# A change to a kernel

A Trainium2 kernel in raw Bass. Each change is traced through the code before it is run; then its result is given, and at the end why.

## The inputs

From the reference program:

~~~python
kernel_name = 'mk_macaron_d1_jaxref_r8_ab15b7'
~~~

The reference program's inputs, by name, type and shape:

~~~text
L0_attn_x: float32 [32, 256, 128]
L0_attn_Wqkv: float32 [384, 128]
L0_attn_bqkv: float32 [384]
L0_attn_Wout: float32 [128, 128]
L0_attn_bout: float32 [128]
L0_attn_proj: float32 [16, 8, 64]
L0_ffn_W1: float32 [128, 512]
L0_ffn_b1: float32 [512]
L0_ffn_W2: float32 [512, 128]
L0_ffn_b2: float32 [128]
L0_ffn_ln_gamma: float32 [128]
L0_ffn_ln_beta: float32 [128]
L0_ffn_Wr: float32 [128, 8]
L0_ffn_br: float32 [8]
~~~

## The kernel

This version passes the check below. Parts that the changes do not touch are left out, as marked.

~~~python
import math
from contextlib import ExitStack
import concourse.bass as bass
from concourse import mybir
F32 = mybir.dt.float32
F16 = mybir.dt.float16
F32R = mybir.dt.float32r
I32 = mybir.dt.int32
ALU = mybir.AluOpType
ACT = mybir.ActivationFunctionType
AX_X = mybir.AxisListType.X
P = 128
# ... lines 13 to 15 left out
SCALE, SPARSITY = 0.8, 0.1
class Steps:
    def __init__(self, eng, sem, before):
        self.eng, self.sem, self.before, self.n = eng, sem, before, 0
    def __call__(self, ins):
# ... lines 21 to 26 stand in the diff
    FF = W1.shape[1]
    E = Wr.shape[1]
    G = B * S // P
    SUB = 4
    T = SUB * P
    NT = G // SUB
    NSEQ = T // S
    FC = FF // P
# ... lines 35 to 37 left out
    HG = 4
    GROUPS = H // HG
    STEPS = COMBOS // 2
    BATCHES = GROUPS * NSEQ
    AW_BUFS = 4 * HG
    COPIES = P // (HG * D)
# ... lines 44 to 46 left out
    x_dram = x_in.rearrange("b (g p) c -> p (b g) c", p=P)
    out_dram = out.rearrange("b (g p) c -> p (b g) c", p=P)
    with ExitStack() as ctx:
        def sb(name, shape, dt=F32):
            return ctx.enter_context(nc.sbuf_tensor(name, shape, dt))
        def bank(name):
            return ctx.enter_context(nc.psum_tensor(name, [P, 512], F32))
        def sem(name):
            return ctx.enter_context(nc.semaphore(name))
# ... lines 56 to 58 left out
        w1 = [sb("w1_clean", [P, FC, P]), sb("w1_perturbed", [P, FC, P])]
        w2 = [sb("w2_clean", [P, FC, P]), sb("w2_perturbed", [P, FC, P])]
        b1c = [sb("b1_clean", [P, FC]), sb("b1_perturbed", [P, FC])]
        b2c = [sb("b2_clean", [P, 1]), sb("b2_perturbed", [P, 1])]
# ... lines 63 to 76 left out
        wqk_l = sb("wqk_l", [P, 2, C], F32R)
        proj_parts = sb("proj_parts", [P, H * M], F32R)
        w1h = [sb("w1h_clean", [P, FC, P], F32R), sb("w1h_perturbed", [P, FC, P], F32R)]
        w1l = [sb("w1l_clean", [P, FC, P], F32R), sb("w1l_perturbed", [P, FC, P], F32R)]
# ... lines 81 to 85 left out
        mag = [sb("abs_w1", [P, FF]), sb("abs_w2", [P, FF])]
        ab1 = sb("abs_b1", [P, FC])
        ab2 = sb("abs_b2", [P, 1])
        ab1_row = sb("abs_b1_row", [P, FF])
        ab2_row = sb("abs_b2_row", [P, C])
        below = [sb(f"below{g}", [P, 2, FF], F16) for g in range(2)]
        mask_top = sb("mask_top", [P, FF])
        mask_bot = sb("mask_bot", [P, FF])
        compared = sb("compared", [P, 2, FC + 1, FF], F16)
        ones16 = sb("ones16", [P, P], F16)
# ... lines 96 to 101 stand in the diff
        n_less = sb("n_less", [P, FC + 1])
        n_more = sb("n_more", [P, FC + 1])
        bn6 = sb("bn6", [P, SUB, 6])
        mv = sb("mean_var", [P, SUB, 2])
# ... lines 106 to 108 left out
        spare = sb("spare", [P, 1])
        gelu_warm = sb("gelu_warm", [P, 1])
        rstd = sb("rstd", [P, SUB])
        ratio = sb("ratio", [P, SUB])
        rstd2 = sb("rstd2", [P, SUB])
        xn = sb("xn", [P, SUB, C])
        xnT = sb("xnT", [P, T])
        xnTh = sb("xnTh", [P, T], F32R)
        xnTl = sb("xnTl", [P, T], F32R)
        v_aug = sb("v_aug", [P, SUB, H, VW])
        z_all = sb("z_all", [P, G, E])
        zmax_all = sb("zmax_all", [P, G])
        ez_all = sb("ez_all", [P, G, E])
# ... lines 122 to 143 left out
        rden = sb("rden", [P, SUB, HG])
        ctxn = sb("ctxn", [P, SUB, C])
        ctxnT = sb("ctxnT", [P, T])
        bk = [bank(f"bank{i}") for i in range(8)]
        X_BANK = bk[7]
        CNT_BANK = [bk[4], bk[5]]
        TOT = 4
# ... lines 151 to 157 left out
        C_BANK = bk[5]
        T_BANK = bk[6]
        w1_loaded = sem("w1_loaded")
        w2_loaded = sem("w2_loaded")
# ... lines 162 to 167 stand in the diff
        const_ready = sem("const_ready")
        setup_step = sem("setup_step")
        setup_psum = sem("setup_psum")
        setup_copied = sem("setup_copied")
        search_step = sem("search_step")
# ... lines 173 to 175 left out
        tot_ready = sem("tot_ready")
# ... lines 177 to 181 left out
        weights_ready = sem("weights_ready")
        stats_step = sem("stats_step")
        stats_ready = sem("stats_ready")
        norm_step = sem("norm_step")
        rstd_ready = sem("rstd_ready")
        xn_ready = sem("xn_ready")
        xnT_psum = sem("xnT_psum")
        xnT_ready = sem("xnT_ready")
        xnTh_step = sem("xnTh_step")
        xnT_split = sem("xnT_split")
        w1h_ready = sem("w1h_ready")
        w1h_p_ready = sem("w1h_p_ready")
# ... lines 194 to 196 left out
        b_ready = sem("b_ready")
# ... lines 198 to 211 left out
        bias_step = sem("bias_step")
        ez_ready = sem("ez_ready")
        prob_step = sem("prob_step")
        hid_psum = sem("hid_psum")
# ... lines 216 to 219 left out
        y_added = sem("y_added")
# ... lines 221 to 234 left out
        ctxn_ready = sem("ctxn_ready")
        ctxnT_psum = sem("ctxnT_psum")
        ctxnT_ready = sem("ctxnT_ready")
        attn_psum = sem("attn_psum")
# ... lines 239 to 246 stand in the diff
            sp.dma_start(w1[0][:, :, :], W1.rearrange("h (c f) -> h c f", c=FC)).then_inc(w1_loaded, 16)
            sp.dma_start(w2[0][:, :, :], W2.rearrange("(c f) h -> f c h", c=FC)).then_inc(w2_loaded, 16)
            sp.dma_start(wqkv_sb[:, :, :], Wqkv.rearrange("(a o) c -> o a c", a=3)).then_inc(w_loaded, 16)
# ... lines 250 to 262 stand in the diff
                for g in range(GROUPS):
                    if not first:
                        sp.wait_ge(feat_psum, 2 * PAIRS * (i - 1) + 4 * (g + 1))
                    for c in range(COPIES):
                        sp.dma_start(qk_stack[c * HG * D:(c + 1) * HG * D, :, g, :].bitcast(F32),
                                     qk_part[c % 2][g * HG * D:(g + 1) * HG * D, :, :].bitcast(F32)).then_inc(stacked[g], 16)
            stack(0, True)
            with sp.Fori(1, NT) as i:
                stack(i, False)
            with sp.Fori(0, NT) as i:
                sp.wait_ge(y_added, 2 * (i + NT) + 3)
                sp.dma_start(out_dram[:, bass.ds(i * SUB, SUB), :], x[:, bass.ds(i * SUB, SUB), :]).then_inc(stored, 16)
            sp.wait_ge(stored, 16 * NT)
        @block.scalar
        def _(act):
            column = lambda v: v.rearrange("(f a) -> f a", a=1)
            row = lambda v, n: v.rearrange("(a c) -> a c", a=1).to_broadcast([P, n])
            for c in range(FC):
                act.dma_start(b1c[0][:, c:c + 1], column(b1[c * P:(c + 1) * P])).then_inc(b_loaded, 16)
            act.dma_start(b2c[0][:, :], column(b2)).then_inc(b_loaded, 16)
            act.dma_start(ab1_row[:, :], row(b1, FF)).then_inc(b_loaded, 16)
            act.dma_start(ab2_row[:, :], row(b2, C)).then_inc(b_loaded, 16)
            for a in range(2):
                act.dma_start(bqk_sb[:, a:a + 1], column(bqkv[a * C:(a + 1) * C])).then_inc(cols_loaded, 16)
            act.dma_start(gamma_sb[:, :], column(gamma)).then_inc(cols_loaded, 16)
            act.dma_start(beta_sb[:, :], column(beta)).then_inc(cols_loaded, 16)
            act.dma_start(bv_rows[:, :], row(bqkv[2 * C:3 * C], C)).then_inc(cols_loaded, 16)
            act.dma_start(bout_rows[:, :], row(bout, C)).then_inc(cols_loaded, 16)
            act.dma_start(br_rows[:, :], row(br, E)).then_inc(cols_loaded, 16)
            def xnT_copy(n):
                act.wait_ge(xnT_psum, n + 1)
                nc.scalar.copy(xnT[:, :], X_BANK[:, :]).then_inc(xnT_ready, 1)
            def ffn_body(t, n):
                for k in range(K2):
# ... lines 297 to 299 left out
                    act.wait_ge(hid_psum, K2 * t + k + 1)
                    if k >= 4:
                        act.wait_ge(hid_used, K2 * t + k - 3)
                    nc.scalar.activation(hid[k % 4][:, :], H_BANK[k % 3][:, :], ACT.Gelu_apprx_tanh,
                                         bias=b1c[e][:, c:c + 1]).then_inc(hid_ready, 1)
                    if k == 1:
                        act.wait_ge(logT_psum, t + 1)
                        nc.scalar.copy(logT[:, :], L_BANK[:, 0:P]).then_inc(logT_ready, 1)
                    if k == 5:
                        act.wait_ge(hid_used, K2 * t + FC)
                        nc.scalar.activation(yT[0][:, :], Y_BANK[0][:, :], ACT.Identity,
                                             bias=b2c[0][:, 0:1]).then_inc(y_ready, 1)
                act.wait_ge(hid_used, K2 * (t + 1))
                nc.scalar.activation(yT[1][:, :], Y_BANK[1][:, :], ACT.Identity,
                                     bias=b2c[1][:, 0:1]).then_inc(y_ready, 1)
            def cnt_copy(b, g):
                act.wait_ge(cnt_psum, 2 * b + g + 1)
                nc.scalar.copy(cnt[g][:, :], CNT_BANK[g][:, 0:2]).then_inc(cnt_ready, 1)
            def ytok_keep(t):
                act.wait_ge(ytok_psum, t + 1)
                nc.scalar.copy(ytok_all[:, bass.ds(t, 1), :, :], TOK_BANK[:, :]).then_inc(ytok_kept, 1)
            def gelu(e, q, k):
                act.wait_ge(hid_psum, q + k + 1)
                if e == 1 or not isinstance(q, int):
                    act.wait_ge(hid_used, q + k - 3)
                nc.scalar.activation(hid[k][:, :], H_BANK[k % (3 if e else 2)][:, :], ACT.Gelu_apprx_tanh,
                                     bias=b1c[e][:, k:k + 1]).then_inc(hid_ready, 1)
            def clean_body(t, first, last):
                gelu(0, FC * t, 0)
                gelu(0, FC * t, 1)
                act.wait_ge(logT_psum, t + 1)
                nc.scalar.copy(logT[:, :], L_BANK[:, 0:P]).then_inc(logT_ready, 1)
                if not last:
                    cnt_copy(2 * t + 1, 0)
                if not first:
                    ytok_keep(t - 1)
                gelu(0, FC * t, 2)
                act.wait_ge(z_psum, t + 1)
                nc.scalar.copy(z_all[:, bass.ds(t * SUB, SUB), :],
                               L_BANK[:, P:2 * P].rearrange("p (g w) -> p g w", g=SUB)[:, :, 0:E]).then_inc(z_raw_ready, 1)
                if not last:
                    cnt_copy(2 * t + 1, 1)
# ... lines 342 to 347 stand in the diff
                act.wait_ge(hid_used, FC * (t + 1))
                nc.scalar.activation(yT[0][:, :], Y_BANK[0][:, :], ACT.Identity, bias=b2c[0][:, 0:1]).then_inc(y_ready, 1)
            def perturbed_body(t, last):
                for k in range(FC):
                    gelu(1, FC * (t + NT), k)
                if last:
# ... lines 354 to 356 left out
                nc.scalar.activation(yT[1][:, :], Y_BANK[1][:, :], ACT.Identity, bias=b2c[1][:, 0:1]).then_inc(y_ready, 1)
            def features(i, p):
                for a, (src, dst) in enumerate(((Q_BANK, qf), (KEY_BANK, kf))):
# ... lines 360 to 363 left out
            def qk_high(i, a):
                act.wait_ge(qk_psum, 2 * i + a + 1)
                if not (isinstance(i, int) and i == 0):
                    for g in range(GROUPS):
                        act.wait_ge(stacked[g], 16 * COPIES * i)
                nc.scalar.activation(qk_part[0][:, a, :], X_BANK[:, :], ACT.Identity,
                                     bias=bqk_sb[:, a:a + 1]).then_inc(qk_high_ready, 1)
            def ctx_copy(i, g):
                act.wait_ge(aw_used, BATCHES * i + NSEQ * (g + 1))
                nc.scalar.copy(ctxT[g % 2][:, :], C_BANK[:, :]).then_inc(ctxT_ready, 1)
            def ctxn_copy(i):
                act.wait_ge(ctxnT_psum, i + 1)
                nc.scalar.copy(ctxnT[:, :], T_BANK[:, :]).then_inc(ctxnT_ready, 1)
            def attn_body(i, n, first, last):
                for p in range(1, PAIRS):
                    features(i, p)
                    if p == 2 and not first:
# ... lines 381 to 385 left out
                    if p in (5, 6) and not last:
                        qk_high(i + 1, p - 5)
                if not last:
                    features(i + 1, 0)
# ... lines 390 to 395 stand in the diff
            nc.scalar.copy(wout_t[:, :], bk[0][:, P:2 * P]).then_inc(setup_copied, 1)
            qk_cols = bk[0][:, 2 * P:4 * P].rearrange("p (a o) -> p a o", a=2)
            nc.scalar.copy(wqk_h[:, :, :], qk_cols).then_inc(setup_copied, 1)
            nc.scalar.copy(wqk_t[:, :, :], qk_cols).then_inc(setup_copied, 1)
            for g in range(2):
                cnt_copy(0, g)
            clean_body(0, True, False)
            with act.Fori(1, NT - 1) as i:
                clean_body(i, False, False)
            clean_body(NT - 1, False, True)
            ytok_keep(NT - 1)
            act.wait_ge(b_ready, 1)
            with act.Fori(0, NT - 1) as i:
                perturbed_body(i, False)
            perturbed_body(NT - 1, True)
            act.wait_ge(cols_loaded, 16 * N_COLS)
# ... lines 412 to 415 left out
            with act.Fori(1, NT - 1) as i:
# ... lines 417 to 419 left out
            with act.Fori(0, NT) as i:
                ffn_body(i + NT, i + 2 * NT)
        @block.gpsimd
        def _(pool):
            nc.gpsimd.memset(proj_copies[:, :], 0.0).then_inc(proj_zeroed, 1)
            nc.gpsimd.memset(ident[:, :], 0.0).then_inc(const_step, 1)
            nc.gpsimd.memset(causal[:, :], 1.0).then_inc(const_step, 1)
            nc.gpsimd.memset(v_aug[:, :, :, :], 0.0).then_inc(const_step, 1)
            nc.gpsimd.memset(wr_g[:, :], 0.0).then_inc(const_step, 1)
            nc.gpsimd.memset(minus_half[:, :], -0.5).then_inc(const_step, 1)
# ... lines 430 to 436 stand in the diff
                nc.gpsimd.affine_select(out=causal[:, lo:lo + P], in_=causal[:, lo:lo + P], compare_op=ALU.is_ge,
# ... lines 438 to 444 stand in the diff
                nc.gpsimd.memset(bits[:, b:b + 1], 1 << (BITS - 1 - b))
                last = nc.gpsimd.memset(bits_f[:, b:b + 1], float(1 << (BITS - 1 - b)))
            last.then_inc(bits_ready, 1)
            def rstd_pow(n):
                pool.wait_ge(stats_ready, n + 1)
                step = Steps(pool, norm_step, 1 * n)
                step(nc.gpsimd.tensor_tensor(var_eps[:, :], mv[:, :, 1], eps_tile[:, :], ALU.add))
                nc.gpsimd.tensor_tensor(rstd[:, :], var_eps[:, :], minus_half[:, :], ALU.pow).then_inc(rstd_ready, 1)
            def second_norm(t, n, dst):
                pool.wait_ge(rstd_ready, n + 1)
                step = Steps(pool, ratio_step, 3 * t)
                step(nc.gpsimd.tensor_tensor(ratio[:, :], mv[:, :, 1], rstd[:, :], ALU.mult))
                step(nc.gpsimd.tensor_tensor(ratio[:, :], ratio[:, :], rstd[:, :], ALU.mult))
# ... lines 458 to 464 left out
            def attn_body(i, n):
                pool.wait_ge(xn_ready, n + 1)
# ... lines 467 to 472 left out
            nc.gpsimd.tensor_copy(w1h[0][:, :, :], w1[0][:, :, :]).then_inc(w1h_ready, 1)
            pool.wait_ge(w1h_ready, 1)
            nc.gpsimd.tensor_tensor(w1l[0][:, :, :], w1[0][:, :, :], w1h[0][:, :, :].bitcast(F32),
                                    ALU.subtract).then_inc(clean_ready, 1)
            pool.wait_ge(cols_loaded, 16 * N_COLS)
# ... lines 478 to 480 left out
            nc.gpsimd.tensor_tensor(proj_parts[low, :], proj_copies[low, :], proj_parts[low, :].bitcast(F32),
                                    ALU.subtract).then_inc(feat_w_ready, 1)
            pool.wait_ge(feat_w_ready, 1)
            pool.wait_ge(setup_copied, 4)
            nc.gpsimd.tensor_tensor(wqk_l[:, :, :], wqk_t[:, :, :], wqk_h[:, :, :].bitcast(F32),
                                    ALU.subtract).then_inc(feat_w_ready, 1)
            def keep_xnT(t):
                pool.wait_ge(xnT_ready, t + 1)
                nc.gpsimd.tensor_copy(xnT_all[:, bass.ds(t, 1), :], xnT[:, :]).then_inc(xnT_kept, 1)
            with pool.Fori(0, NT - 1) as i:
                second_norm(i, i, rstd2_all[:, bass.ds(i * SUB, SUB)])
# ... lines 492 to 496 left out
            with pool.Fori(0, NT) as i:
                nc.gpsimd.tensor_tensor(ez_all[:, bass.ds(i * SUB, SUB), :], two[:, :, :],
                                        z_all[:, bass.ds(i * SUB, SUB), :], ALU.pow).then_inc(ez_ready, 1)
            rstd_pow(NT)
            with pool.Fori(0, NT) as i:
                attn_body(i, i + NT)
            with pool.Fori(0, NT) as i:
                ffn_body(i + NT, i + 2 * NT)
        @block.vector
        def _(dve):
            V = nc.vector
            setup = Steps(dve, setup_step, 0)
# ... lines 509 to 516 stand in the diff
                dve.wait_ge(loaded, 16)
                setup(magnitude(mag[g][:, :], (w1, w2)[g][0][:, :, :].rearrange(flat)))
            def compare(g):
                for col in range(2):
                    last = V.tensor_scalar(below[g][:, col, :], mag[g][:, :], trial[g][:, col:col + 1].bitcast(F32),
                                           None, ALU.is_lt)
# ... lines 523 to 540 stand in the diff
            dve.wait_ge(bias_step, 4)
            for c in range(FC + 1):
                one, every = (ab1[:, c:c + 1], ab1_row) if c < FC else (ab2[:, 0:1], ab2_row)
                for way, (n_, op) in enumerate(((n_less, ALU.is_lt), (n_more, ALU.is_gt))):
                    V.tensor_scalar(compared[:, way, c, 0:every.shape[1]], every[:, :], one, None, op, ALU.add,
                                    accum_out=n_[:, c:c + 1]).then_inc(bias_step, 1)
            dve.wait_ge(x0_loaded, 16)
            stats(0, 0)
            dve.wait_ge(bits_ready, 1)
            step = Steps(dve, search_step, 0)
# ... lines 551 to 561 stand in the diff
                step = Steps(dve, search_step, 6 * (BITS - 1) + 2)
# ... lines 563 to 573 stand in the diff
                dve.wait_ge(step, count)
                V.tensor_tensor(xnTl[:, :], src, xnTh[:, :].bitcast(F32), ALU.subtract).then_inc(split_ready, 1)
            def split_xnT(n):
                dve.wait_ge(xnT_ready, n + 1)
                split(xnT[:, :], xnTh_step, n + 1, xnT_split)
            def add_expert(t, e, tile):
                dve.wait_ge(ytok_psum, 2 * t + e + 1)
                for g in range(SUB):
                    xt = x[:, bass.ds(tile * SUB + g, 1), :]
                    last = V.scalar_tensor_tensor(out=xt, in0=YTOK_BANK[:, g * P:(g + 1) * P],
                                                  scalar=prob[:, e, g:g + 1], in1=xt, op0=ALU.mult, op1=ALU.add)
                last.then_inc(y_added, 1)
            def probabilities(t, powers):
                dve.wait_ge(ez_ready, t + 1)
                step = Steps(dve, prob_step, 4 * t)
                step(V.tensor_reduce(esum[:, :], powers[:, :, 1:E], AX_X, ALU.add))
                step(V.tensor_tensor(etot[:, :], esum[:, :], powers[:, :, 0], ALU.add))
                step(V.reciprocal(erec[:, :], etot[:, :]))
                V.scalar_tensor_tensor(out=prob[:, 0, :], in0=powers[:, :, 0], scalar=0.5, in1=erec[:, :],
                                       op0=ALU.mult, op1=ALU.mult)
# ... lines 594 to 609 stand in the diff
                step = Steps(dve, z_all_step, 0)
                za = z_all[:, :, :]
                step(V.tensor_tensor(za, za, rstd2_all[:, :].unsqueeze(2).to_broadcast([P, G, E]), ALU.mult))
                step(V.tensor_tensor(za, za, logit_b[:, :].unsqueeze(1).to_broadcast([P, G, E]), ALU.add))
                step(V.tensor_reduce(zmax_all[:, :], za, AX_X, ALU.max))
                V.tensor_tensor(za, za, zmax_all[:, :].unsqueeze(2).to_broadcast([P, G, E]),
                                ALU.subtract).then_inc(z_all_ready, 1)
            def split_again(t):
                split(xnT_all[:, bass.ds(t, 1), :].rearrange("p a t -> p (a t)"), again_step, t + 1, xnT_split_again)
            def add_perturbed(t):
                dve.wait_ge(ytok_psum, NT + t + 1)
                dve.wait_ge(y_added, 2 * t + 2)
                for g in range(SUB):
                    xt = x[:, bass.ds(t * SUB + g, 1), :]
                    last = V.scalar_tensor_tensor(out=xt, in0=YTOK_BANK[:, g * P:(g + 1) * P],
# ... lines 625 to 638 stand in the diff
                else:
                    split_again(t + 1)
                for g in range(SUB):
                    xt = x[:, bass.ds(t * SUB + g, 1), :]
                    done = V.scalar_tensor_tensor(out=xt, in0=ytok_all[:, bass.ds(t, 1), g, :],
                                                  scalar=prob[:, 0, g:g + 1], in1=xt, op0=ALU.mult, op1=ALU.add)
                done.then_inc(y_added, 1)
            def ffn_body(t, n, tile, following, before):
# ... lines 647 to 649 left out
                stats(n + 1, following)
                dve.wait_ge(z_psum, t + 1)
                step = Steps(dve, z_step, 3 * (t - NT))
                raw = L_BANK[:, P:2 * P].rearrange("p (g w) -> p g w", g=SUB)[:, :, 0:E]
                step(V.tensor_tensor(z[:, :, :], raw, rstd2[:, :].unsqueeze(2).to_broadcast([P, SUB, E]), ALU.mult))
                step(V.tensor_tensor(z[:, :, :], z[:, :, :], logit_b[:, :].unsqueeze(1).to_broadcast([P, SUB, E]), ALU.add))
                step(V.tensor_reduce(zmax[:, :], z[:, :, :], AX_X, ALU.max))
                V.tensor_tensor(z[:, :, :], z[:, :, :], zmax[:, :].unsqueeze(2).to_broadcast([P, SUB, E]),
                                ALU.subtract).then_inc(z_ready, 1)
                dve.wait_ge(xnT_psum, n + 1)
                normalise(n + 1, following)
                probabilities(t, ez[:, :, :])
                dve.wait_ge(hid_psum, K2 * (t + 1))
                split_xnT(n + 1)
                add_expert(t, 0, tile)
            def scores_masked(i, m, first):
# ... lines 666 to 669 left out
                V.tensor_tensor(aw[m % AW_BUFS][:, :], S_BANK[m % 3][:, 0:AW], causal[:, :], ALU.mult).then_inc(aw_ready, 1)
            def ctx_normalised(i, g):
# ... lines 672 to 677 left out
                V.tensor_tensor(part, raw[:, :, :, 0:D], rden[:, :, :].unsqueeze(3).to_broadcast([P, SUB, HG, D]),
                                ALU.mult).then_inc(ctxn_ready, 1)
            def attn_finished(i, tile):
# ... lines 681 to 683 left out
                V.tensor_tensor(xt, X_BANK[:, :].rearrange("p (s c) -> p s c", s=SUB), xt, ALU.add).then_inc(attn_added, 1)
            def qk_low(i, a):
                dve.wait_ge(qk_high_ready, 2 * i + a + 1)
                V.scalar_tensor_tensor(out=qk_part[1][:, a, :], in0=X_BANK[:, :], scalar=bqk_sb[:, a:a + 1],
                                       in1=qk_part[0][:, a, :].bitcast(F32), op0=ALU.add,
                                       op1=ALU.subtract).then_inc(qk_low_ready, 1)
# ... lines 690 to 696 left out
            def attn_body(i, n, following, before, last):
                first = before is None
                for s in range(STEPS):
# ... lines 700 to 705 left out
                    if s == 2:
                        stats(n + 1, following)
                    if s == 4 and not first:
                        attn_finished(i - 1, before)
                    if s == 5:
                        dve.wait_ge(xnT_psum, n + 1)
                        normalise(n + 1, following)
                    if s >= 6 and s % 4 == 2:
                        ctx_normalised(i, (s - 6) // 4)
                    if s == 8:
                        split_xnT(n + 1)
                    if s in (10, 12) and not last:
                        qk_low(i + 1, s // 2 - 5)
            normalise(0, 0)
            dve.wait_ge(const_ready, 1)
            dve.wait_ge(w_loaded, 16 * N_W)
            dve.wait_ge(cols_loaded, 16 * N_COLS)
# ... lines 723 to 734 stand in the diff
            def perturb(top, bot, clean, pert):
                step(V.scalar_tensor_tensor(out=bot, in0=top, scalar=-2.0, in1=bot, op0=ALU.mult, op1=ALU.add))
                step(V.tensor_scalar(top, clean, SCALE, None, ALU.mult))
                step(V.scalar_tensor_tensor(out=bot, in0=bot, scalar=-1.0, in1=top, op0=ALU.max, op1=ALU.mult))
                step(V.tensor_tensor(pert, clean, bot, ALU.add))
            def perturb_matrix(g, w):
# ... lines 741 to 769 stand in the diff
                attn_body(i, i + NT, i + 1, i - 1, False)
            attn_body(NT - 1, 2 * NT - 1, 0, NT - 2, True)
            ctx_normalised(NT - 1, GROUPS - 1)
            attn_finished(NT - 1, NT - 1)
            ffn_body(NT, 2 * NT, 0, 1, None)
            with dve.Fori(1, NT) as i:
# ... lines 776 to 778 left out
        def _(pe):
            mm = nc.tensor.matmul
            pe.wait_ge(const_ready, 1)
            def count(b, g):
                pe.wait_ge(mask_ready, 2 * b + g + 1)
                for col in range(2):
                    for c in range(FC):
                        last = mm(CNT_BANK[g][:, col:col + 1], below[g][:, col, c * P:(c + 1) * P],
                                  ones16[:, 0:1], start=(c == 0), stop=(c == FC - 1))
# ... lines 788 to 794 stand in the diff
                    last = nc.tensor.transpose(X_BANK[:, g * P:(g + 1) * P], xn[:, g, :], ident[:, :])
                last.then_inc(xnT_psum, 1)
            def mm3(dst, wh, wl):
                mm(dst, wh, xnTh[:, :], start=True, stop=False)
                mm(dst, wh, xnTl[:, :], start=False, stop=False)
                return mm(dst, wl, xnTh[:, :], start=False, stop=True)
            def y_transposed(t, e):
                pe.wait_ge(y_ready, 2 * t + e + 1)
                pe.wait_ge(y_added, 2 * t + e + 1)
# ... lines 804 to 807 left out
            def logits():
                for g in range(SUB):
                    last = mm(L_BANK[g * VW:(g + 1) * VW, 0:P], wr_g[:, :], xnT[:, g * P:(g + 1) * P], start=True,
# ... lines 811 to 817 left out
            def clean_body(t, first, last):
                def hidden(k):
                    if k >= 2:
                        pe.wait_ge(hid_ready, FC * t + k - 1)
                    mm3(H_BANK[k % 2][:, :], w1h[0][:, k, :], w1l[0][:, k, :]).then_inc(hid_psum, 1)
                def output(k):
                    pe.wait_ge(hid_ready, FC * t + k + 1)
                    mm(Y_BANK[0][:, :], w2[0][:, k, :], hid[k][:, :], start=(k == 0), stop=(k == FC - 1)).then_inc(hid_used, 1)
                pe.wait_ge(xnT_split, t + 1)
                hidden(0)
                hidden(1)
                logits()
                if not last:
                    count(2 * t + 1, 0)
                if not first:
                    clean_transposed(t - 1)
                hidden(2)
                if not last:
                    total(2 * t + 1, 0)
                pe.wait_ge(logT_ready, t + 1)
                nc.tensor.transpose(L_BANK[:, P:2 * P], logT[:, :], ident[:, :]).then_inc(z_psum, 1)
                output(0)
                if not last:
                    count(2 * t + 1, 1)
                hidden(3)
                if not last:
                    total(2 * t + 1, 1)
                output(1)
                if not last:
                    count(2 * t + 2, 0)
                    xn_transposed(t + 1)
                    total(2 * t + 2, 0)
                output(2)
                if not last:
                    count(2 * t + 2, 1)
                output(3)
                if not last:
                    total(2 * t + 2, 1)
            def perturbed_body(t, first, last):
                def hidden(k):
                    if k == 3:
                        pe.wait_ge(hid_ready, FC * (t + NT) + 1)
                    mm3(H_BANK[k % 3][:, :], w1h[1][:, k, :], w1l[1][:, k, :]).then_inc(hid_psum, 1)
                def output(k):
                    pe.wait_ge(hid_ready, FC * (t + NT) + k + 1)
                    mm(Y_BANK[1][:, :], w2[1][:, k, :], hid[k][:, :], start=(k == 0), stop=(k == FC - 1)).then_inc(hid_used, 1)
                pe.wait_ge(xnT_split_again, t + 1)
                hidden(0)
                hidden(1)
# ... lines 867 to 874 stand in the diff
                output(2)
                output(3)
            def perturbed_transposed(t):
                pe.wait_ge(y_ready, NT + t + 1)
                pe.wait_ge(y_added, 2 * t + 1)
                for g in range(SUB):
                    last = nc.tensor.transpose(YTOK_BANK[:, g * P:(g + 1) * P], yT[1][:, g * P:(g + 1) * P], ident[:, :])
                last.then_inc(ytok_psum, 1)
            def ffn_body(t, n, first):
                def hidden(k):
                    e, c = divmod(k, FC)
                    if k >= 3:
                        pe.wait_ge(hid_ready, K2 * t + k - 2)
                    mm3(H_BANK[k % 3][:, :], w1h[e][:, c, :], w1l[e][:, c, :]).then_inc(hid_psum, 1)
                def output(k):
                    e, c = divmod(k, FC)
                    pe.wait_ge(hid_ready, K2 * t + k + 1)
                    last = mm(Y_BANK[e][:, :], w2[e][:, c, :], hid[k % 4][:, :], start=(c == 0), stop=(c == FC - 1))
                    last.then_inc(hid_used, 1)
                pe.wait_ge(xnT_split, n + 1)
# ... lines 895 to 931 left out
            def qk_projected(i, a):
                if a == 1:
                    pe.wait_ge(qk_low_ready, 2 * i + 1)
                mm3(X_BANK[:, :], wqk_h[:, a, :], wqk_l[:, a, :]).then_inc(qk_psum, 1)
            def features(i, p, first):
                if p % 2 == 0:
                    pe.wait_ge(stacked[p // 2], 16 * COPIES * (i + 1))
# ... lines 939 to 965 left out
            def context(i, g, b):
# ... lines 967 to 970 left out
                pe.wait_ge(aw_ready, COMBOS * i + 2 * HG * g + 2 * b + 6)
# ... lines 972 to 983 left out
            def attn_body(i, n, first, last):
                for s in range(STEPS):
# ... lines 986 to 1009 left out
                    if s == 9 and not last:
                        pe.wait_ge(xnT_split, n + 2)
# ... lines 1012 to 1020 left out
            pe.wait_ge(w_loaded, 16 * N_W)
            pe.wait_ge(cols_loaded, 16 * N_COLS)
# ... lines 1023 to 1028 left out
            mm(bk[1][:, 64:64 + E], beta_wide[:, :], wr_l[:, :], start=True, stop=True).then_inc(logit_b_psum, 1)
# ... lines 1030 to 1033 left out
                count(0, g)
                total(0, g)
            clean_body(0, True, False)
            with pe.Fori(1, NT - 1) as i:
# ... lines 1038 to 1055 stand in the diff
            with pe.Fori(1, NT - 1) as i:
                attn_body(i, i + NT, False, False)
            attn_body(NT - 1, 2 * NT - 1, False, True)
            ctx_transposed(NT - 1, GROUPS - 1)
# ... lines 1060 to 1063 left out
            with pe.Fori(1, NT) as i:
# ... lines 1065 to 1083 left out
~~~

## The check

Each version is built for the chip and then run in the instruction-level simulator with its race detector on. The run must end, and the outputs must be finite and agree with the reference within bounds. A version can fail by a data race, a semaphore race, a deadlock, NaN or inf, wrong values, a read of memory that it has not written, or a refusal by the build. The simulator fills memory that was never written with NaN and refuses most reads of bytes that still belong to an earlier tile.

## Change 1, to the kernel above

~~~diff
--- before.py
+++ after.py
@@ -21,6 +21,8 @@
         self.n += 1
         ins.then_inc(self.sem, 1)
         self.eng.wait_ge(self.sem, self.before + self.n)
+def changed(n):
+    return max(1, int(n * SPARSITY / 2))
 def macaron_kernel(nc, x_in, Wqkv, bqkv, Wout, bout, proj, W1, b1, W2, b2, gamma, beta, Wr, br, out):
     B, S, C = x_in.shape
     H, D, M = proj.shape
@@ -96,6 +98,7 @@
         found = [sb(f"found{g}", [P, 2], I32) for g in range(2)]
         trial = [sb(f"trial{g}", [P, 2], I32) for g in range(2)]
         keep = [sb(f"keep{g}", [P, 2], I32) for g in range(2)]
+        minus_most = sb("minus_most", [P, 2, 2], F16)
         cnt = [sb(f"cnt{g}", [P, 2], F16) for g in range(2)]
         bits = sb("bits", [P, BITS], I32)
         bits_f = sb("bits_f", [P, BITS])
@@ -162,6 +165,7 @@
         w_loaded = sem("w_loaded")
         cols_loaded = sem("cols_loaded")
         x0_loaded = sem("x0_loaded")
+        x1_loaded = sem("x1_loaded")
         x_loaded = sem("x_loaded")
         proj_zeroed = sem("proj_zeroed")
         const_step = sem("const_step")
@@ -239,8 +243,8 @@
         attn_added = sem("attn_added")
         bout_added = sem("bout_added")
         stored = sem("stored")
-        N_W, N_COLS, N_B, N_X = 3, 7 + COPIES * HG, FC + 3, 5
-        XL = (G - SUB) // N_X
+        N_W, N_COLS, N_B, N_X = 3, 7 + COPIES * HG, FC + 3, 7
+        XL = (G - 2 * SUB) // N_X
         block = ctx.enter_context(nc.Block())
         @block.sync
         def _(sp):
@@ -250,13 +254,14 @@
             sp.dma_start(wout_sb[:, :], Wout).then_inc(w_loaded, 16)
             sp.dma_start(wr_sb[:, :], Wr).then_inc(w_loaded, 16)
             sp.dma_start(x[:, 0:SUB, :], x_dram[:, 0:SUB, :]).then_inc(x0_loaded, 16)
+            sp.dma_start(x[:, SUB:2 * SUB, :], x_dram[:, SUB:2 * SUB, :]).then_inc(x1_loaded, 16)
             sp.wait_ge(proj_zeroed, 1)
             for c in range(COPIES):
                 for j in range(HG):
                     lo = c * HG * D + j * D
                     sp.dma_start(proj_copies[lo:lo + D, :].rearrange("d (g j m) -> d g j m", j=HG, m=M)[:, :, j, :],
                                  proj.rearrange("(g j) d m -> d g j m", j=HG)[:, :, j, :]).then_inc(cols_loaded, 16)
-            for lo in range(SUB, G, XL):
+            for lo in range(2 * SUB, G, XL):
                 sp.dma_start(x[:, lo:lo + XL, :], x_dram[:, lo:lo + XL, :]).then_inc(x_loaded, 16)
             def stack(i, first):
                 sp.wait_ge(qk_low_ready, 2 * (i + 1))
@@ -342,6 +347,8 @@
                 gelu(0, FC * t, 3)
                 if not last:
                     cnt_copy(2 * t + 2, 0)
+                    act.wait_ge(xnT_psum, t + 2)
+                    nc.scalar.copy(xnTh[:, :], X_BANK[:, :]).then_inc(xnTh_step, 1)
                     act.wait_ge(xnT_kept, t + 1)
                     xnT_copy(t + 1)
                     cnt_copy(2 * t + 2, 1)
@@ -390,6 +397,8 @@
                 ctx_copy(i, GROUPS - 1)
             act.wait_ge(b_loaded, 16 * N_B)
             nc.scalar.activation(gelu_warm[:, :], b2c[0][:, :], ACT.Gelu_apprx_tanh)
+            act.wait_ge(xnT_psum, 1)
+            nc.scalar.copy(xnTh[:, :], X_BANK[:, :]).then_inc(xnTh_step, 1)
             xnT_copy(0)
             act.wait_ge(setup_psum, 1)
             nc.scalar.copy(wv_t[:, :], bk[0][:, 0:P]).then_inc(setup_copied, 1)
@@ -430,7 +439,13 @@
             nc.gpsimd.memset(eps_tile[:, :], EPS).then_inc(const_step, 1)
             nc.gpsimd.memset(two[:, :, :], 2.0).then_inc(const_step, 1)
             nc.gpsimd.memset(ones16[:, :], 1.0).then_inc(const_step, 1)
-            pool.wait_ge(const_step, 8)
+            for g, n_w in enumerate((C * FF, FF * C)):
+                for col, most in enumerate((changed(n_w) - 1, n_w - changed(n_w))):
+                    nc.gpsimd.memset(minus_most[:, g, col:col + 1], -float(most // P)).then_inc(const_step, 1)
+            pool.wait_ge(const_step, 12)
+            for g, n_w in enumerate((C * FF, FF * C)):
+                for col, most in enumerate((changed(n_w) - 1, n_w - changed(n_w))):
+                    nc.gpsimd.memset(minus_most[0:most % P, g, col:col + 1], -float(most // P + 1)).then_inc(const_step, 1)
             nc.gpsimd.affine_select(out=ident[:, :], in_=ident[:, :], compare_op=ALU.not_equal, fill=1.0,
                                     base=0, pattern=[[-1, P]], channel_multiplier=1).then_inc(const_step, 1)
             for lo in (0, S):
@@ -438,7 +453,7 @@
                                         fill=0.0, base=0, pattern=[[1, P]],
                                         channel_multiplier=-1).then_inc(const_step, 1)
             nc.gpsimd.memset(v_aug[:, :, :, D:D + 1], 1.0).then_inc(const_step, 1)
-            pool.wait_ge(const_step, 12)
+            pool.wait_ge(const_step, 20)
             nc.gpsimd.memset(etot[:, :], 0.0).then_inc(const_ready, 1)
             nc.gpsimd.memset(erec[:, :], 0.0).then_inc(y_added, 1)
             for b in range(BITS):
@@ -509,8 +524,6 @@
             flat = "p c f -> p (c f)"
             def magnitude(dst, src):
                 return V.tensor_scalar(dst.bitcast(I32), src.bitcast(I32), 0x7FFFFFFF, None, ALU.bitwise_and)
-            def changed(n):
-                return max(1, int(n * SPARSITY / 2))
             for g in range(2):
                 setup(V.memset(found[g][:, :], 0))
             for g, loaded in enumerate((w1_loaded, w2_loaded)):
@@ -523,18 +536,20 @@
                 last.then_inc(mask_ready, 1)
             def accept(g, b, before):
                 dve.wait_ge(tot_ready, before + 1)
-                for col, most in enumerate((changed(C * FF) - 1, C * FF - changed(C * FF))):
-                    last = V.tensor_scalar(keep[g][:, col:col + 1], CNT_BANK[g][:, TOT + col:TOT + col + 1], float(most),
-                                           bits_f[:, bass.ds(b, 1)], ALU.is_le, ALU.mult)
-                return last
-            def stats(n, tile):
-                for g in range(SUB):
-                    V.bn_stats(bn6[:, g, :], x[:, bass.ds(tile * SUB + g, 1), :]).then_inc(stats_step, 1)
+                return V.tensor_scalar(keep[g][:, :], CNT_BANK[g][:, TOT:TOT + 2], 0.0, bits_f[:, bass.ds(b, 1)],
+                                       ALU.is_le, ALU.mult)
+            def stats_part(g, tile):
+                V.bn_stats(bn6[:, g, :], x[:, bass.ds(tile * SUB + g, 1), :]).then_inc(stats_step, 1)
+            def stats_end(n):
                 dve.wait_ge(stats_step, SUB * (n + 1))
                 V.memset(spare[:, :], 0.0)
                 for g in range(SUB):
                     last = V.bn_aggr(mv[:, g, :], bn6[:, g, :])
                 last.then_inc(stats_ready, 1)
+            def stats(n, tile):
+                for g in range(SUB):
+                    stats_part(g, tile)
+                stats_end(n)
             dve.wait_ge(b_loaded, 16 * N_B)
             for dst, src in ((ab1, b1c[0]), (ab2, b2c[0]), (ab1_row, ab1_row), (ab2_row, ab2_row)):
                 magnitude(dst[:, :], src[:, :]).then_inc(bias_step, 1)
@@ -551,11 +566,14 @@
             for g in range(2):
                 step(V.tensor_tensor(trial[g][:, :], found[g][:, :], bits[:, 0:1].to_broadcast([P, 2]), ALU.bitwise_or))
                 compare(g)
-            def search_round(b, g):
-                step = Steps(dve, search_step, 6 * (b - 1) + 2 + 3 * g)
-                step(accept(g, b - 1, 2 * (b - 1) + g))
-                step(V.scalar_tensor_tensor(out=trial[g][:, :], in0=keep[g][:, :], scalar=bits[:, bass.ds(b, 1)],
-                                            in1=found[g][:, :], op0=ALU.bitwise_or, op1=ALU.bitwise_or))
+            def decide(b, g):
+                accept(g, b - 1, 2 * (b - 1) + g).then_inc(search_step, 1)
+            def propose(b, g):
+                dve.wait_ge(search_step, 6 * (b - 1) + 3 * g + 3)
+                V.scalar_tensor_tensor(out=trial[g][:, :], in0=keep[g][:, :], scalar=bits[:, bass.ds(b, 1)],
+                                       in1=found[g][:, :], op0=ALU.bitwise_or, op1=ALU.bitwise_or).then_inc(search_step, 1)
+            def test(b, g):
+                dve.wait_ge(search_step, 6 * (b - 1) + 3 * g + 4)
                 compare(g)
                 V.tensor_tensor(found[g][:, :], found[g][:, :], keep[g][:, :], ALU.bitwise_or).then_inc(search_step, 1)
             def search_end():
@@ -563,11 +581,13 @@
                 for g in range(2):
                     step(accept(g, BITS - 1, 2 * (BITS - 1) + g))
                     step(V.tensor_tensor(found[g][:, :], found[g][:, :], keep[g][:, :], ALU.bitwise_or))
+            def normalise_part(g, tile):
+                return V.tensor_scalar(xn[:, g, :], x[:, bass.ds(tile * SUB + g, 1), :], mv[:, g, 0:1],
+                                       rstd[:, g:g + 1], ALU.subtract, ALU.mult)
             def normalise(n, tile):
                 dve.wait_ge(rstd_ready, n + 1)
                 for g in range(SUB):
-                    last = V.tensor_scalar(xn[:, g, :], x[:, bass.ds(tile * SUB + g, 1), :], mv[:, g, 0:1],
-                                           rstd[:, g:g + 1], ALU.subtract, ALU.mult)
+                    last = normalise_part(g, tile)
                 last.then_inc(xn_ready, 1)
             def split(src, step, count, split_ready):
                 V.tensor_copy(xnTh[:, :], src).then_inc(step, 1)
@@ -594,16 +614,34 @@
                 step(V.scalar_tensor_tensor(out=prob[:, 1, :], in0=esum[:, :], scalar=0.5, in1=erec[:, :],
                                             op0=ALU.mult, op1=ALU.mult))
             def clean_body(t):
-                search_round(2 * t + 1, 0)
+                decide(2 * t + 1, 0)
                 dve.wait_ge(rstd2_ready, t + 1)
-                stats(t + 1, t + 1)
-                search_round(2 * t + 1, 1)
+                stats_part(0, t + 1)
+                propose(2 * t + 1, 0)
+                stats_part(1, t + 1)
+                test(2 * t + 1, 0)
+                stats_part(2, t + 1)
+                stats_part(3, t + 1)
+                stats_end(t + 1)
+                decide(2 * t + 1, 1)
+                propose(2 * t + 1, 1)
+                test(2 * t + 1, 1)
                 dve.wait_ge(xnT_psum, t + 1)
-                normalise(t + 1, t + 1)
-                search_round(2 * t + 2, 0)
-                search_round(2 * t + 2, 1)
-                dve.wait_ge(hid_psum, FC * (t + 1))
-                split_xnT(t + 1)
+                decide(2 * t + 2, 0)
+                dve.wait_ge(rstd_ready, t + 2)
+                normalise_part(0, t + 1)
+                propose(2 * t + 2, 0)
+                normalise_part(1, t + 1)
+                test(2 * t + 2, 0)
+                decide(2 * t + 2, 1)
+                normalise_part(2, t + 1)
+                propose(2 * t + 2, 1)
+                normalise_part(3, t + 1).then_inc(xn_ready, 1)
+                test(2 * t + 2, 1)
+                low_part(t + 1)
+            def low_part(n):
+                dve.wait_ge(xnTh_step, n + 1)
+                V.tensor_tensor(xnTl[:, :], X_BANK[:, :], xnTh[:, :].bitcast(F32), ALU.subtract).then_inc(xnT_split, 1)
             def logits_shifted():
                 dve.wait_ge(z_raw_ready, NT)
                 dve.wait_ge(rstd2_ready, NT)
@@ -625,14 +663,14 @@
                                                   scalar=prob[:, 1, g:g + 1], in1=xt, op0=ALU.mult, op1=ALU.add)
                 last.then_inc(y_added, 1)
             def perturbed_body(t, first, last):
+                if last:
+                    stats(NT, 0)
                 if not first:
                     add_perturbed(t - 1)
                 if last:
-                    stats(NT, 0)
-                probabilities(t, ez_all[:, bass.ds(t * SUB, SUB), :])
-                if last:
                     dve.wait_ge(xnT_psum, NT)
                     normalise(NT, 0)
+                probabilities(t, ez_all[:, bass.ds(t * SUB, SUB), :])
                 dve.wait_ge(hid_psum, FC * (t + NT + 1))
                 if last:
                     split_xnT(NT)
@@ -723,12 +761,14 @@
             setup(V.tensor_scalar(wr_g[:, 0:E], wr_sb[:, :], gamma_sb[:, 0:1], LOG2E, ALU.mult, ALU.mult))
             setup(V.tensor_scalar(wr_l[:, :], wr_sb[:, :], LOG2E, None, ALU.mult))
             setup(V.tensor_copy(beta_wide[:, :], beta_sb[:, 0:1].to_broadcast([P, P])))
-            split_xnT(0)
+            low_part(0)
             dve.wait_ge(logit_b_psum, 1)
             V.scalar_tensor_tensor(out=logit_b[:, :], in0=br_rows[:, :], scalar=LOG2E, in1=bk[1][:, 64:64 + E],
                                    op0=ALU.mult, op1=ALU.add).then_inc(logit_b_copied, 1)
+            dve.wait_ge(x1_loaded, 16)
+            clean_body(0)
             dve.wait_ge(x_loaded, 16 * N_X)
-            with dve.Fori(0, NT - 1) as i:
+            with dve.Fori(1, NT - 1) as i:
                 clean_body(i)
             search_end()
             step = Steps(dve, perturb_step, 0)
@@ -741,29 +781,31 @@
                 step(V.tensor_scalar(mask_top[:, :], mag[g][:, :], found[g][:, 1:2].bitcast(F32), None, ALU.is_ge))
                 step(V.tensor_scalar(mask_bot[:, :], mag[g][:, :], found[g][:, 0:1].bitcast(F32), None, ALU.is_le))
                 perturb(mask_top[:, :], mask_bot[:, :], w[0][:, :, :].rearrange(flat), w[1][:, :, :].rearrange(flat))
-            perturb_matrix(0, w1)
-            V.tensor_copy(w1h[1][:, :, :], w1[1][:, :, :]).then_inc(w1h_p_ready, 1)
-            dve.wait_ge(w1h_p_ready, 1)
-            V.tensor_tensor(w1l[1][:, :, :], w1[1][:, :, :], w1h[1][:, :, :].bitcast(F32), ALU.subtract).then_inc(weights_ready, 1)
-            perturb_matrix(1, w2)
-            V.memset(spare[:, :], 0.0).then_inc(weights_ready, 1)
-            dve.wait_ge(bias_step, 4 + 2 * (FC + 1))
-            for cols, clean, pert, n_b in ((slice(0, FC), b1c[0], b1c[1], FF), (slice(FC, FC + 1), b2c[0], b2c[1], C)):
+            def perturb_biases(cols, clean, pert, n_b):
                 w = clean.shape[1]
                 few = changed(n_b) - 1
                 step(V.tensor_scalar(mask_top[:, 0:w], n_more[:, cols], float(few), None, ALU.is_le))
                 step(V.tensor_scalar(mask_bot[:, 0:w], n_less[:, cols], float(few), None, ALU.is_le))
                 perturb(mask_top[:, 0:w], mask_bot[:, 0:w], clean[:, :], pert[:, :])
-            V.memset(spare[:, :], 0.0).then_inc(b_ready, 1)
+            perturb_matrix(0, w1)
+            V.tensor_copy(w1h[1][:, :, :], w1[1][:, :, :]).then_inc(w1h_p_ready, 1)
+            dve.wait_ge(w1h_p_ready, 1)
+            V.tensor_tensor(w1l[1][:, :, :], w1[1][:, :, :], w1h[1][:, :, :].bitcast(F32), ALU.subtract).then_inc(weights_ready, 1)
+            logits_shifted()
             dve.wait_ge(hid_psum, FC * NT)
             split_again(0)
-            logits_shifted()
+            dve.wait_ge(bias_step, 4 + 2 * (FC + 1))
+            perturb_biases(slice(0, FC), b1c[0], b1c[1], FF)
+            perturb_biases(slice(FC, FC + 1), b2c[0], b2c[1], C)
+            V.memset(spare[:, :], 0.0).then_inc(b_ready, 1)
+            perturb_matrix(1, w2)
+            V.memset(spare[:, :], 0.0).then_inc(weights_ready, 1)
             perturbed_body(0, True, False)
             with dve.Fori(1, NT - 1) as i:
                 perturbed_body(i, False, False)
             perturbed_body(NT - 1, False, True)
+            qk_low(0, 0)
             add_perturbed(NT - 1)
-            qk_low(0, 0)
             qk_low(0, 1)
             attn_body(0, NT, 1, None, False)
             with dve.Fori(1, NT - 1) as i:
@@ -788,7 +830,8 @@
                 last.then_inc(cnt_psum, 1)
             def total(b, g):
                 pe.wait_ge(cnt_ready, 2 * b + g + 1)
-                mm(CNT_BANK[g][:, TOT:TOT + 2], ones16[:, :], cnt[g][:, :], start=True, stop=True).then_inc(tot_ready, 1)
+                mm(CNT_BANK[g][:, TOT:TOT + 2], ones16[:, :], minus_most[:, g, :], start=True, stop=False)
+                mm(CNT_BANK[g][:, TOT:TOT + 2], ones16[:, :], cnt[g][:, :], start=False, stop=True).then_inc(tot_ready, 1)
             def xn_transposed(n):
                 pe.wait_ge(xn_ready, n + 1)
                 for g in range(SUB):
@@ -867,8 +910,13 @@
                 if not first:
                     perturbed_transposed(t - 1)
                 hidden(2)
-                output(0)
-                hidden(3)
+                if first:
+                    hidden(3)
+                    pe.wait_ge(weights_ready, 2)
+                    output(0)
+                else:
+                    output(0)
+                    hidden(3)
                 output(1)
                 if last:
                     xn_transposed(NT)
@@ -1038,18 +1086,18 @@
                 clean_body(i, False, False)
             clean_body(NT - 1, False, True)
             clean_transposed(NT - 1)
-            pe.wait_ge(weights_ready, 2)
+            pe.wait_ge(weights_ready, 1)
             pe.wait_ge(ytok_kept, NT)
             perturbed_body(0, True, False)
             with pe.Fori(1, NT - 1) as i:
                 perturbed_body(i, False, False)
             perturbed_body(NT - 1, False, True)
-            perturbed_transposed(NT - 1)
-            pe.wait_ge(y_added, 2 * NT + 1)
             pe.wait_ge(feat_w_ready, 2)
             pe.wait_ge(xnT_split, NT + 1)
             qk_projected(0, 0)
+            perturbed_transposed(NT - 1)
             qk_projected(0, 1)
+            pe.wait_ge(y_added, 2 * NT + 1)
             features(0, 0, True)
             v_projected(0)
             attn_body(0, NT, True, False)
~~~

### Trace

1. Hunks in order.
- `changed` becomes a module function.
- New `minus_most` [P,2,2] F16; new semaphore `x1_loaded`.
- `N_X` 5→7 and `XL=(G-2*SUB)//N_X`; SP loads x groups SUB..2*SUB separately, the rest from 2*SUB.
- ACT `clean_body` and setup: a copy X_BANK→`xnTh`, incrementing `xnTh_step`.
- Pool: 8 memsets for `minus_most`, waits 8→12 and 12→20.
- DVE `accept`: one instruction against 0.0.
- `stats` and `normalise` cut into parts; `search_round` cut into `decide`/`propose`/`test`.
- `clean_body` interleaved; `low_part` replaces `split_xnT` there, and its waits on `hid_psum` and `xnT_ready` go.
- `perturbed_body`: `stats(NT,0)` and `normalise(NT,0)` earlier.
- `clean_body(0)` peeled off before the `x_loaded` wait.
- Perturbation reordered: W1, logits, split, biases, W2.
- PE: `total` is two matmuls; the first perturbed tile waits `weights_ready` 2 before `output(0)`; `qk_projected(0,0)` precedes `perturbed_transposed(NT-1)`, and DVE `qk_low(0,0)` precedes `add_perturbed(NT-1)`.

2. Constants on Pool. The eight base memsets are ident, causal, v_aug, wr_g, minus_half, eps_tile, two and ones16. Four new ones make 12, matching `pool.wait_ge(const_step, 12)`. Then 4 partial memsets, ident's select, 2 causal selects and the v_aug column give 20, matching the second wait. The overlapping partial memsets start only after 12. PE waits `const_ready`, which follows 20, so `minus_most` is written before `total` reads it.

3. Values. Indexing such as `hid[k]` over FC and `hid[k % 4]` fits FC=4, FF=512, C=128, so n_w=65536 and changed=3276. The limits are 3275 = 25·128+75 and 62260 = 486·128+52. The partial memsets cover partitions 0:75 and 0:52, starting at 0. Values -25, -26, -486 and -487 are exact in fp16. The ones matmul sums them to -3275 and -62260; adding the counts and testing `<= 0` equals the old test.

4. Accumulation in `total`. `start=True` then `start=False` on columns 4:6, back to back on PE. The Trainium skill's PSUM page says the first clears the bank's bits and the next adds. The count groups in that bank are already finished and copied (`cnt_ready`), and clearing bits leaves data alone. `accept` reads one PSUM tensor with an immediate and a [P,1] pointer, both legal.

5. `search_step`. The prelude gives 2. Round b=1, g=0: decide makes 3, propose waits 6·0+0+3=3 and makes 4, test waits 4 and makes 5. g=1: decide 6, propose waits 6, makes 7, test waits 7, makes 8. b=2, g=0: decide 9, wait 9. The last round ends at 6·(BITS-1)+2, which `search_end` takes as base. `keep[g]` and `found[g]` are read only after the matching waits. `below[g]` is rewritten after `tot_ready` of the previous round, so PE has finished reading it.

6. Stats and normalise. `stats_end(t+1)` waits SUB·(t+2), exactly the parts issued. The `rstd2_ready` wait still precedes the write of `mv`. `xn` is rewritten after `xnT_psum` t+1; `rstd_ready` t+2 precedes the first part; `xn_ready` sits on part 3. No lost wait here.

7. Does the interleave deadlock? `normalise_part(3)` now follows `propose(2t+2,1)`, which needs `total(2t+1,1)`. PE issues that before `output(1)`, hence before `xn_transposed(t+1)`. PE's `count(2t+2,0)` precedes that transpose and needs `test(2t+2,0)`, which needs no later total than `total(2t+1,0)`. ACT does `cnt_copy(2t+2,0)`, then waits `xnT_psum` t+2, in PE's order. DVE's `low_part` comes after `test(2t+2,1)`, so PE's last count is fed. The cycle is not there.

8. `xnT`: PE's `logits()` reads it after waiting `xnT_split`, which used to imply `xnT_ready` and no longer does. Is the read unordered? At t≥1 the previous body ended with `total(2t,1)`, waiting `cnt_ready` from `cnt_copy(2t,1)`, which ACT issues after `xnT_copy(t)`. The skill calls ACT strict FIFO, so the copy has finished. At t=0, PE's `total(0,g)` waits `cnt_copy(0,g)`, also behind `xnT_copy(0)`. Those two waits order the read.

9. `xnTh`/`xnTl` overwrites without the `hid_psum` wait. ACT writes `xnTh` after `xnT_psum` t+2; PE issued `hidden(3)` before that transpose, and matmuls complete in order. DVE writes `xnTl` after `xnTh_step`, inheriting this. DVE's earlier read of `xnTh` precedes `xnT_split` t+1, on which PE waited. Counts: ACT gives NT increments, so `split_xnT(NT)` makes NT+1 and waits NT+1.

10. X_BANK: after `xnTh_step`, ACT's `xnT_copy` and DVE's `low_part` both read bank 7, with nothing between them. The skill's PSUM page says even read against read on one bank and quadrant raises a collision on silicon. Both are reads, so no value depends on their order; a detector built on conflicting accesses needs a write. The next PE write, `xn_transposed(t+2)`, waits both through `xnT_split` and the `cnt_ready` chain. This stays an open risk, not a certain fault.

11. x loads. NT-1 bodies with two rounds each and XL dividing evenly fit G=64: 56/7=8, seven DMAs, 16·7 waited. `clean_body(0)` touches only tile 1, groups 4..7, after `x1_loaded`.

12. Perturbed phase. W1 is ready at `weights_ready` 1, W2 at 2. `output(0)` of the first tile waits 2, and `hidden(3)` before it needs only gelu 0, whose `b_ready` now comes before W2. ACT's `hid_used` waits before the gelus at that tile reach only FC·NT, all clean outputs. `mask_top` reuse is guarded by Steps. `split_again(0)` keeps its `hid_psum` FC·NT wait. `stats(NT,0)` in tile NT-1 reads tile 0, finished in tile 1's body.

13. Tail. `qk_projected(0,0)` waits `xnT_split` NT+1, whose split waited `xnT_ready`, so X_BANK is free. DVE's `qk_low(0,0)` needs ACT's `qk_high(0,0)`; the call is in left-out lines. `perturbed_transposed(NT-1)` wants `y_added` 2NT-1, and DVE's last `perturbed_body` brings it to 2NT. It precedes `qk_projected(0,1)`, so `add_perturbed(NT-1)` is fed. That one writes only X_BANK; `features` still follows `y_added` 2NT+1.

14. Weighing: counts agree, the two removed waits are replaced by chains, and no cycle was found. The riskiest new access is PE's read of `xnT` without `xnT_ready`, closed by `pe.wait_ge(cnt_ready, 2 * b + g + 1)`. The remaining doubt is the pair of simultaneous reads of X_BANK, which could be reported as a bank conflict. The forecast is a pass.

Verdict before the run: it passes the check (chance of passing: 75 in 100).

### Result

The version failed with a data race.

~~~text
PsumBankConflict: PSUM bank conflict (core 0): DVE READ(bank7) and the earlier Activation READ(bank7) both use PSUM bank 7, partitions 0-31, and nothing orders them: the earlier instruction is Activation instruction #17 and engine DVE is only synchronized with Activation instructions through #16.
Prior Instruction I-193 : ACT TensorCopy wait:S[xnT_psum]>=1 out=[dt.float32@xnT_set:[[512, 128], [1, 512]]] in=[dt.float32@bank7_set:[[512, 128], [1, 512]]]  update:S[xnT_ready]++1
Current Instruction I-1031 : DVE TensorTensor wait:S[xnTh_step]>=1 out=[dt.float32r@xnTl_set:[[512, 128], [1, 512]]] in=[dt.float32@bank7_set:[[512, 128], [1, 512]], dt.float32@xnTh_set:[[512, 128], [1, 512]]] op=AluOpType.subtract  update:S[xnT_split]++1
~~~

## Trying a fix

Step 10 found this pair: I-193 is `xnT_copy(0)`, Activation #17, and I-1031 is `low_part(0)`, released by #16's `xnTh_step`. Bank 7 allows no unordered reads by two engines on one quadrant. `low_part` needs `xnT_ready` at `n + 1`, which covers every call.

~~~diff
--- before.py
+++ after.py
@@ -641,4 +641,5 @@
                 low_part(t + 1)
             def low_part(n):
+                dve.wait_ge(xnT_ready, n + 1)
                 dve.wait_ge(xnTh_step, n + 1)
                 V.tensor_tensor(xnTl[:, :], X_BANK[:, :], xnTh[:, :].bitcast(F32), ALU.subtract).then_inc(xnT_split, 1)
~~~

The count `n + 1` of `xnT_ready` comes from the ACT read of the same tile, so the DVE read follows it; the next PE write follows `xnT_split`. ACT's copy of tile t+1 needs `xnT_kept` t+1 and the transpose, neither of which needs `low_part(t + 1)`, so no cycle appears. The old `split_xnT` waited here for the same count. A second fault may be hidden in the reordered perturbed phase or tail, whose left-out lines cannot be checked. Chance of passing: 84 in 100.

The patched version passed the check.

The pass confirms the missing order between the bank 7 reads; the patched version was not run on a chip. The patch cures the fault: `low_part` keeps its read of `X_BANK` but starts after `xnT_copy` of the same tile. It gives up any overlap of those two instructions. The `xnTh_step` wait remains, though `xnT_ready` already implies it.

## Why change 1 failed

The deciding rule is on the Trainium skill's PSUM page: accesses by two engines to one bank and quadrant must be ordered, even when both only read. Before the change, `split_xnT` waited `xnT_ready` and read `xnT` from SBUF, so DVE did not touch the bank there.

A chip could meet the same fault: the page measured a ScalarE read against a VectorE read raising `PSUM_COLLISION`, with colliding reads mostly returning wrong data. In the setup, ACT's second read follows the first with no unmet wait between, but DVE runs other setup steps before `low_part(0)`, so whether the two reads overlap depends on timing (not run).

The trace in hindsight. Step 10 went wrong. It named the right pair, ACT's `xnT_copy` and DVE's `low_part` on bank 7 with "nothing between them", and cited the read-against-read rule. It then set this aside with "a detector built on conflicting accesses needs a write", which nothing printed supports and the run refuted.

"Both are reads, so no value depends on their order" is also false on a chip: the same page says colliding readers mostly get wrong data. Step 14 repeated the error by calling the pair a "remaining doubt" and forecasting a pass.

The recounted figures of steps 2, 3, 5 and 13 (20 increments, 3275 and 62260, the `search_step` values, `y_added` 2NT) agree with the code. The trace named no second fault, and the patched version showed none in the check.

To carry over. When a change moves an engine's operand from an SBUF copy to the PSUM bank itself, list every other engine's access to the same bank and quadrant, reads included, and check that each is ordered before or after the new access. Where one has to come before, the awaited count must be reached only once that access itself has finished, not an earlier instruction of the same engine.
